# A change to a kernel

A Trainium2 kernel in raw Bass. Each change is traced through the code before it is run; then its result is given, and at the end why.

## The inputs

The reference program's inputs, by name, type and shape:

~~~text
L0_attn_x: float32 [1, 2048, 128]
L0_attn_Wq: float32 [16, 128, 64]
L0_attn_Wk: float32 [16, 128, 64]
L0_attn_Wv: float32 [16, 128, 64]
L0_attn_Wp: float32 [1024, 128]
L0_attn_bp: float32 [128]
L0_attn_rel_table: float32 [33, 16]
L0_ffn_w_gate: float32 [352, 128]
L0_ffn_w_up: float32 [352, 128]
L0_ffn_w_down: float32 [128, 352]
~~~

## The kernel

This version passes the check below. Parts that the changes do not touch are left out, as marked.

~~~python
from contextlib import ExitStack
import concourse.bass as bass
from concourse import mybir
F32 = mybir.dt.float32
F16 = mybir.dt.float16
BF16 = mybir.dt.bfloat16
I32 = mybir.dt.int32
ALU = mybir.AluOpType
ACT = mybir.ActivationFunctionType
AX = mybir.AxisListType
RMAX = bass.bass_isa.ReduceOp.max
P = 128
T = 2048
C = 128
H = 16
D = 64
I = 352
BLOCK = 16
MAX_REL = 16
NT = T // P
NC4 = T // 512
NCH = T // 256
# ... lines 23 to 28 stand in the diff
    _tiles = [(j, 256) for j in range(2 * _c + 1)] + [(2 * _c + 1, 128)]
    for _a in range(0, len(_tiles), 4):
        GROUPS.append((_c, [(j, 256 * n, w) for n, (j, w) in enumerate(_tiles[_a:_a + 4])]))
NG = len(GROUPS)
LAST_GROUP = [max(g for g in range(NG) if GROUPS[g][0] == c) for c in range(NCH)]
def group_columns(g):
    _, tiles = GROUPS[g]
    return tiles[-1][1] + tiles[-1][2]
def band_regions(g):
    c, tiles = GROUPS[g]
# ... lines 39 to 49 left out
    return sum(1 for x in BANDED if x <= g)
# ... lines 51 to 53 left out
    for keys in (256, 128):
        pair = [i for i in tiles if (i + 1) % 4 == keys // P]
# ... lines 56 to 58 left out
NM0 = len(max_items(range(NT // 2)))
MAX_ITEMS = max_items(range(NT // 2)) + max_items(range(NT // 2, NT))
NM = len(MAX_ITEMS)
assert NM % 2 == 0
HI_LAG, LO_LAG, LAG = 1, 2, 4
NR = 4
MAX_AT = 2
SPLIT_SLOT = 12
PEEL = 7
# ... lines 68 to 98 stand in the diff
    return kind, hh, c
def use_before(u, heads):
# ... lines 101 to 109 stand in the diff
        def pb(name, cols):
            return ctx.enter_context(nc.psum_tensor(name, [P, cols], F32))
        def sem(name):
            return ctx.enter_context(nc.semaphore(name))
        st = [pb("scoresT0", 1024), pb("scoresT1", 1024)]
        mx = pb("max_scores", 1024)
        ov = pb("out_acc", 512)
        misc = pb("misc", 512)
# ... lines 118 to 124 stand in the diff
        w_units = sb("w_units", [P, P])
        w_scaled = sb("w_scaled", [P, P])
        w16 = sb("w_parts", [P, 2, 2, P], F16)
        x16 = sb("x_parts", [P, 2, T], F16)
        vs = [sb(f"v_head{p}", [P, NT * VW], F16) for p in range(2)]
        t_hi = sb("qk_hi", [P, T], F16)
        t_lo = sb("qk_lo", [P, T], F16)
# ... lines 132 to 134 left out
        mb = [ops[:, 4 + p, :] for p in (0, 1)]
        sc = [ops[:, 6 + p, :] for p in (0, 1)]
# ... lines 137 to 140 left out
        on = sb("out_pair", [P, NT, P])
# ... lines 142 to 146 left out
        id32 = sb("id32", [P, P])
        id16 = sb("id16", [P, P], F16)
# ... lines 149 to 158 stand in the diff
        wp_sb = sb("wp", [P, H // 2, C])
        bp_sb = sb("bp", [P, C])
        amax = xt[:, late:late + 4 * I // BLOCK]
        qscale = xt[:, late + 4 * I // BLOCK:late + 8 * I // BLOCK]
# ... lines 163 to 167 left out
        xmax, xscale = (sb(n, [P, 4 * C // BLOCK]) for n in ("x_amax", "x_qscale"))
        xinv = xt[:, late + 8 * I // BLOCK:late + 8 * I // BLOCK + 4 * C // BLOCK]
# ... lines 170 to 179 stand in the diff
        qa, qb, res, res2 = (pf[:, 0:1408], pf[:, 1408:2816], pf[:, 2816:3328], pf[:, 3328:3840])
        xa, xbb = of[:, 6144:6656], of[:, 6656:7168]
        hid, hq, xq = hf[:, 0:1408], hf[:, 1408:2816], hf[:, 2816:3328]
        hqt, xqt, yt = of[:, 0:1536], of[:, 1536:2048], of[:, 4096:4608]
        wa, wb = of[:, 0:1024], of[:, 2048:3072]
# ... lines 185 to 205 stand in the diff
        w_place = sem("w_place")
        w_units_ready, x_high, x_low = sem("w_units_ready"), sem("x_high"), sem("x_low")
        w_loaded = [sem("w_loaded0"), sem("w_loaded1")]
        v_loaded = [sem("v_loaded0"), sem("v_loaded1")]
        proj_ready, qk_hi, qk_lo = sem("proj_ready"), sem("qk_hi_done"), sem("qk_lo_done")
        shuf = [sem(f"shuffled{c}") for c in range(2)]
        mx_filled, mx_reduced, m16_ready = sem("mx_filled"), sem("mx_reduced"), sem("m16_ready")
# ... lines 213 to 229 left out
        def load_w(sp, i, h):
            p = h % 2
            for n, w in enumerate((wq, wk)):
                src = w[bass.ds(i * 2 + h, 1), :, :].rearrange("o c d -> (o c) d")
                sp.dma_start(wqk[p][:, D * n:D * n + D], src).then_inc(w_loaded[p], 16)
        def shuffle(sp, i, h, half):
# ... lines 236 to 243 left out
            sp.dma_start(both, t_hi[D:P, cols].rearrange("p (o n) -> p o n", o=1).to_broadcast([D, 2, 1024]))\
                .then_inc(shuf[half], 16)
            for dst, src in ((ma[p][0:D], t_hi[0:D]), (ma[p][D:P], t_hi[0:D]), (sa[p][D:P], t_lo[D:P]),
                             (mb[p][0:D], t_lo[0:D])):
# ... lines 248 to 257 stand in the diff
                if h == 1:
                    sp.wait_ge(proj_ready, NC4)
# ... lines 260 to 264 left out
        def misc_free(pe, i, event):
            kind, h, c = event
            if kind == "proj":
# ... lines 268 to 273 stand in the diff
            p = h % 2
# ... lines 275 to 286 stand in the diff
            pe.wait_ge(shuf[0 if n < NM0 else 1], i * 160 + 80 * (h + 1))
            if h or n >= 2:
                pe.wait_ge(mx_reduced, at(i, h, NM, n - 1))
            bank = mx[:, 512 * (n % 2):512 * (n % 2) + 512]
            for t, key, keys, col in segs:
                end = (t + 1) * P
                own = key <= t * P < key + keys
                beside = not own and key <= t * P - MAX_REL < key + keys
                last = pe.matmul(bank[:, col:col + keys], ma[p][:, t * P:t * P + P], sa[p][:, key:key + keys],
                                 start=True, stop=not (own or beside))
                if own:
                    a = max(key, t * P - MAX_REL) if t else 0
                    b0 = a - (t * P - MAX_REL)
                    last = pe.matmul(bank[:, col + a - key:col + end - key], idb[:],
                                     bias_max[:, bass.ds(i * 2 + h, 1), b0:BAND].rearrange("p o n -> p (o n)"),
                                     start=False, stop=True)
                if beside:
                    a = t * P - MAX_REL
                    last = pe.matmul(bank[:, col + a - key:col + keys], idb[:],
                                     bias_max[:, bass.ds(i * 2 + h, 1), 0:MAX_REL].rearrange("p o n -> p (o n)"),
                                     start=False, stop=True)
            last.then_inc(mx_filled, 1)
        def spread_max(pe, i, h, c):
            pe.wait_ge(m16_ready, at(i, h, 2, c // 2 + 1))
            for n in range(4):
                t = 4 * c + n
                last = pe.matmul(misc[:, P * n:P * n + P], m16[:, t:t + 1].to_broadcast([P, P]), id16[:],
                                 start=True, stop=True)
            last.then_inc(mb_ready, 1)
# ... lines 316 to 328 left out
        def weigh(pe, i, h, g):
# ... lines 330 to 352 left out
            last.then_inc(pv_done, 1)
        def turn_out(pe, i, h, c):
            pe.wait_ge(norm_done, at(i, h, NCH, 2 * c + 2))
            for n in range(4):
                last = pe.transpose(misc[:, P * n:P * n + P], on[:, 4 * c + n, :], id32[:])
            last.then_inc(tr_ready, 1)
        def qk_high(act, i, h, c):
# ... lines 360 to 366 stand in the diff
                v.wait_ge(st_ready, at(i, h - 1, NG, 1))
            v.tensor_copy(mb[h % 2][D:P, 512 * c:512 * c + 512], misc[D:P, 0:512]).then_inc(mb_done, 1)
        def keep_out(v, i, h, c):
            v.wait_ge(tr_ready, i * NC4 + ((h - 1) // 2 * NC4 + c + 1))
            v.tensor_copy(ot(i + (h - 1) // 2)[:, 512 * c:512 * c + 512], misc[:, 0:512]).then_inc(tr_done, 1)
        def add_bands(v, i, h, g):
            v.wait_ge(st_ready, at(i, h, NG, g + 1))
# ... lines 374 to 398 left out
        def split_w(pool, i, h):
            p = h % 2
            w16_free = held(pool, at(i, h - 2, NC4, NC4)) if h >= 2 else 0
            mul = held(pool, at(i, h, 1, 0))
            last = held(pool, at(i, h - 1, 1, 0)) if h >= 2 else 0
            pool.wait_ge(w_loaded[p], i * 32 + (h // 2 + 1) * 32)
            if h >= 2:
                pool.wait_ge(w_low, last)
                pool.wait_ge(proj_ready, w16_free)
            pool.tensor_tensor(w_scaled[:], wqk[p][:], w_units[:], ALU.mult).then_inc(w_mul, 1)
            pool.tensor_tensor(w16[:, p, 0, :], wqk[p][:], w_units[:], ALU.mult).then_inc(w_high, 1)
            pool.wait_ge(w_mul, mul)
            pool.wait_ge(w_high, mul)
            pool.tensor_tensor(w16[:, p, 1, :], w_scaled[:], w16[:, p, 0, :], ALU.subtract).then_inc(w_low, 1)
        def prob_low(pool, i, h, g):
            pool.wait_ge(hi_done, at(i, h, NG, g + 1))
            n = group_columns(g)
            pool.tensor_tensor(pl[g % 4][:, 0:n], pr[:, g % NR, 0:n], ph[g % 4][:, 0:n], ALU.subtract).then_inc(lo_done, 1)
# ... lines 417 to 423 stand in the diff
            v.wait_ge(mx_filled, at(i, h, NM, n + 1))
            keys, a = segs[0][2], 512 * (n % 2)
            flat = mxp[:].rearrange("p t n -> p (t n)")
            if len(segs) == 1:
                dst, src = flat[:, outs[0]:outs[0] + 1], mx[:, a:a + keys]
            else:
                dst = flat[:, outs[0]:outs[1] + 1:outs[1] - outs[0]]
                src = mx[:, a:a + 2 * keys].rearrange("p (s k) -> p s k", k=keys)
            v.tensor_reduce(dst, src, AX.X, ALU.max).then_inc(mx_reduced, 1)
        def max_combine(v, i, h, half):
            rows = slice(NT // 2 * half, NT // 2 * half + NT // 2)
            v.wait_ge(mx_reduced, at(i, h, NM, NM if half else NM0))
            v.tensor_reduce(mxt[:, rows], mxp[:, rows, :], AX.X, ALU.max).then_inc(mxt_ready, 1)
            v.wait_ge(mxt_ready, at(i, h, 2, half + 1))
            if h:
                v.wait_ge(mb_ready, at(i, h - 1, NC4, 2 * half + 2))
            v.tensor_scalar(m16[:, rows], mxt[:, rows], 2.0 ** -21, None, ALU.mult, ALU.max, accum_out=mx_top[:]).then_inc(m16_ready, 1)
# ... lines 441 to 454 left out
        def slot(engine, eng, i, u, begin=0, end=10 ** 9):
# ... lines 456 to 459 left out
            use = bank_use(u, heads)
            items = slot_items(u, heads)
            if engine == "pe":
                if here:
                    scores(eng, i, h, s)
                for head, n in items[:1]:
# ... lines 466 to 472 stand in the diff
                    max_fill(eng, i, head, n)
# ... lines 474 to 481 stand in the diff
                if old(LO_LAG):
                    prob_low(eng, i, *lagged(u, LO_LAG))
                if s == SPLIT_SLOT and h + 2 < heads:
                    split_w(eng, i, h + 2)
            elif engine == "dve":
# ... lines 487 to 493 left out
                for head, n in items[1:]:
                    max_reduce(eng, i, head, n)
                for head, n in items:
# ... lines 497 to 503 stand in the diff
                cols = slice(0, 6 * C) if part == 0 else slice(6 * C, 6 * C + I)
                if part == step == 0:
                    eng.wait_ge(t_in, 16 * 7)
                    eng.wait_ge(st_ready, (H - 1) * NG)
                else:
                    eng.wait_ge(wquant, 10 * part + step)
                fp4_step(eng, wraw[:, cols], wraw[:, cols], wa, wb, cols.stop - cols.start, step).then_inc(wquant, 1)
# ... lines 511 to 522 left out
        def attend(pe, c, bank, first=0, end=H // 2):
# ... lines 524 to 550 left out
        def keep_weights(act, n):
            act.wait_ge(wt_ready, n + 1)
            a = WEIGHT_BANK[n]
            if n < 2:
                act.activation(wgu[:, I * n:I * n + I], mx[:, a:a + I], ACT.Copy).then_inc(wt_done, 1)
            else:
# ... lines 557 to 563 stand in the diff
        def fp4_step(v, src, dst, a, b, n, step):
            scales = amax[:, 0:n // BLOCK], qscale[:, 0:n // BLOCK], qinv[:, 0:n // BLOCK]
# ... lines 566 to 599 left out
        def fp4_multiply(eng, a, dst, scale, n):
            return eng.tensor_tensor(blocks(dst, n), blocks(a, n), wide(scale, n), ALU.mult)
        NH = 2 * I
        def tile_pair(t, k):
# ... lines 604 to 633 stand in the diff
            for n, w in enumerate((w_gate, w_up)):
                for t in range(3):
                    rows = min(P, I - P * t)
                    sp.dma_start(wraw[0:rows, C * (3 * n + t):C * (3 * n + t) + C], w[P * t:P * t + rows, :]).then_inc(t_in, 16)
            sp.dma_start(wraw[:, 6 * C:6 * C + I], w_down).then_inc(t_in, 16)
# ... lines 639 to 642 left out
                sp.wait_ge(fin_rd, c + 1)
                sp.dma_start(o[c], res2.rearrange("p (t c) -> p t c", t=4)).then_inc(out_sem, 16)
# ... lines 645 to 698 stand in the diff
            for c in range(NC4):
                for k in range(2):
# ... lines 701 to 706 left out
                for k in range(2):
                    if k == 0:
                        pool.wait_ge(hr_rd, c + 1)
                    if c:
                        pool.wait_ge(hqt_ps, 2 * c)
# ... lines 712 to 742 stand in the diff
            def root():
                roots[0] += 1
# ... lines 745 to 760 left out
            for c in range(NC4 + 2):
# ... lines 762 to 776 left out
                    silu(c, 3)
                if 0 < c <= NC4:
# ... lines 779 to 824 stand in the diff
            pe.wait_ge(norm_done, H * NCH)
            def turn_y(c):
# ... lines 827 to 854 left out
            for c in range(NC4 + 1):
# ... lines 856 to 874 left out
                if c:
# ... lines 876 to 879 left out
                    for t in range(4):
                        for n in range(3):
                            rows = min(P, I - P * n)
                            last = pe.matmul(ov[:, P * t:P * t + P], hqt[0:rows, 512 * n + P * t:512 * n + P * t + P],
                                             wd[0:rows, n, :], start=(n == 0), stop=(n == 2))
                    last.then_inc(z_ps, 1)
        @block.vector
        def _(v):
            n_links = [0]
            def link(ins):
# ... lines 890 to 981 stand in the diff
            v.wait_ge(pv_done, H * NG)
            norms = [0]
            def norm(src, dst):
                norms[0] += 1
                for t in range(4):
                    last = v.bn_stats(bn[:, t, :], src[:, C * t:C * t + C])
# ... lines 988 to 1044 left out
def kernel(**inputs):
# ... lines 1046 to 1051 left out
    for name in _INS:
        a = _np.ascontiguousarray(inputs[name])
        arrays[f"in_{name}_dram"] = a
        args.append(nc.dram_tensor(f"in_{name}_dram", a.shape, _mybir.dt.from_np(a.dtype), kind="ExternalInput").ap())
    for i, (shape, dtype) in enumerate(_OUTS):
        dt = _mybir.dt.from_np(_np.dtype(dtype))
        args.append(nc.dram_tensor(f"out_{i}_dram", shape, dt, kind="ExternalOutput").ap())
# ... lines 1059 to 1062 left out
~~~

## The check

Each version is built for the chip and then run in the instruction-level simulator with its race detector on. The run must end, and the outputs must be finite and agree with the reference within bounds. A version can fail by a data race, a semaphore race, a deadlock, NaN or inf, wrong values, a read of memory that it has not written, or a refusal by the build. The simulator fills memory that was never written with NaN and refuses most reads of bytes that still belong to an earlier tile. The race detector takes semaphore waits and drains, with what follows from them, as order. Queue order serves between TensorE's matmuls and transposes, except in the row-tile case below; on another engine it does not order a compute instruction's write after an earlier compute instruction's read, whatever the distance. It also counts as data races, when nothing orders them, two engines on one PSUM bank and 32-partition quadrant, reads included; two matmuls from different row tiles of one tiling mode into one bank and quadrant; and two Pool instructions in which different Q7 cores both read or both write the same 16 partitions, the cores being counted from each operand's start partition. Most reads of SBUF or PSUM bytes last written under another tensor's name are refused, padding included.

## Change 1, to the kernel above

~~~diff
--- before.py
+++ after.py
@@ -23,6 +23,8 @@
 BAND = P + MAX_REL
 VW = 2 * D + 2
 BIG = 2.0 ** 100
+MASK = -(2.0 ** 64)
+LINE = 2 * P + MAX_REL
 EPS = 1e-5
 GROUPS = []
 for _c in range(NCH):
@@ -68,31 +70,26 @@
 BANK_USES = {1: ("proj", 1, 3), 4: ("mb", 0, 2), 6: ("mb", 0, 3), 10: ("mb", 1, 0), 11: ("mb", 1, 1),
              14: ("proj", 2, 0), 18: ("proj", 2, 1), 19: ("proj", 2, 2)}
 ODD_USES = {7: ("tr", 0, 0), 13: ("tr", 0, 1), 16: ("tr", 0, 2)}
-EVEN_USES = {5: ("tr", -1, 3)}
+EVEN_USES = {5: ("tr", -1, 3), 7: ("v", 2, 0), 9: ("v", 2, 1), 13: ("v", 2, 2), 16: ("v", 2, 3)}
+FIRST_HEAD = {**BANK_USES, **EVEN_USES, 4: (None, 0, 0), 0: ("proj", 1, 0), 1: ("proj", 1, 1), 2: ("proj", 1, 2),
+              3: ("proj", 1, 3), 5: ("mb", 0, 2), 6: ("mb", 0, 3)}
 ITEM_COUNTS = [2, 1, 2, 1, 1, 2, 2, 2, 2, 3, 2, 2, 1, 2, 2, 2, 1, 2, 2, 2]
 ITEMS_AT = [list(range(sum(ITEM_COUNTS[:k]), sum(ITEM_COUNTS[:k + 1]))) for k in range(NG)]
 assert sum(ITEM_COUNTS) == NM
-PRE_ITEMS = sum(ITEM_COUNTS[:NG - MAX_AT])
+FIRST_COUNTS = [6, 5, 5, 5, 5] + [2] * 5 + [2, 2, 3, 2, 2, 2, 2, 3, 2, 2]
+assert sum(FIRST_COUNTS[:5]) == NM - NM0 and sum(FIRST_COUNTS[5:]) == sum(ITEM_COUNTS[:NG - MAX_AT])
 def slot_items(u, heads):
     h, s = divmod(u, NG)
+    if h == 0:
+        a = sum(FIRST_COUNTS[:s]) + NM0
+        return [divmod(n, NM) for n in range(a, a + FIRST_COUNTS[s])]
     head = h if s < MAX_AT else h + 1
     return [(head, n) for n in ITEMS_AT[(s - MAX_AT) % NG]] if head < heads else []
-FIRST_USES = [("proj", 0, c) for c in range(NC4)] + [("mb", 0, 0), ("mb", 0, 1)] + [("proj", 1, c) for c in range(3)]
-_after = {-1: [("proj", 0, 0)], 1: [("proj", 0, 1)], 5: [("proj", 0, 3)], 3: [("proj", 0, 2), ("scales", 0, 0)], 7: [("x", 0, 0)], 11: [("bias", 0, 0)], 14: [("parts", 0, 0)]}
-for _n in range(PRE_ITEMS):
-    _after.setdefault(12 + _n // 2 if _n < NM0 else 17 + 15 * (_n - NM0) // (PRE_ITEMS - NM0), []).append(("max", 0, _n))
-for _v, _use in ((20, ("mb", 0, 0)), (22, ("mb", 0, 1)), (25, ("proj", 1, 0)), (27, ("proj", 1, 1)), (29, ("proj", 1, 2))):
-    _after.setdefault(_v, []).append(_use)
-PREPARATION = []
-for _n in range(-1, 2 * NT):
-    PREPARATION += ([("v", 0, _n)] if _n >= 0 else []) + _after.get(_n, [])
-assert [e for e in PREPARATION if e[0] in ("proj", "mb")] == FIRST_USES
-assert sum(e[0] == "max" for e in PREPARATION) == PRE_ITEMS
-POOL_V = [n for n in range(2 * NT) if n % 2 or n >= 14]
-DVE_V = [n for n in range(2 * NT) if n not in POOL_V]
+LAST_FIRST_USE = ("mb", 0, 1)
 def bank_use(u, heads=10 ** 9):
     h, s = divmod(u, NG)
-    kind, dh, c = {**BANK_USES, **(ODD_USES if h % 2 else EVEN_USES)}.get(s, (None, 0, 0))
+    uses = FIRST_HEAD if h == 0 else {**BANK_USES, **(ODD_USES if h % 2 else EVEN_USES)}
+    kind, dh, c = uses.get(s, (None, 0, 0))
     hh = h + dh
     if kind is None or hh < 0 or hh >= heads:
         return None
@@ -101,9 +98,9 @@
     u -= 1
     while u >= 0 and not bank_use(u, heads):
         u -= 1
-    return bank_use(u, heads) if u >= 0 else FIRST_USES[-1]
+    return bank_use(u, heads) if u >= 0 else LAST_FIRST_USE
 def layer_kernel(nc, x, wq, wk, wv, wp, bp, rel_table, w_gate, w_up, w_down, out):
-    band_dram = nc.dram_tensor("band_scratch", (2, H, P * (BAND + 1)), F32, kind="Internal").ap()
+    band_dram = nc.dram_tensor("band_scratch", (2, H, LINE), F32, kind="Internal").ap()
     with ExitStack() as ctx:
         def sb(name, shape, dt=F32):
             return ctx.enter_context(nc.sbuf_tensor(name, shape, dt))
@@ -118,7 +115,7 @@
         xb = sb("x_tokens", [P, NT, C])
         xt = sb("x_channels", [P, T])
         vo = sb("v_then_out", [P, H, NT * VW // 2])
-        v16 = vo[:].rearrange("p h n -> p (h n)").bitcast(F16).rearrange("p (h t w) -> p h t w", h=H, w=VW)
+        v16 = vo[:].rearrange("p h n -> p (h n)").bitcast(F16).rearrange("p (n w) -> p n w", w=VW)
         bias_keys = sb("bias_keys", [P, H, BAND])
         bias_max = sb("bias_max", [P, H, BAND], BF16)
         wqk = [sb(f"wqk{p}", [P, P]) for p in range(2)]
@@ -149,10 +146,10 @@
         idb = sb("idb", [P, P], BF16)
         table = sb("table", [P, H])
         pick = sb("pick", [P, 2 * MAX_REL])
-        band_rows = sb("band_rows", [P, 2, BAND + 1])
-        stat = sb("stat", [P, 5])
-        big = sb("largest", [P, 5])
-        k8 = sb("scales", [P, 20])
+        stat = sb("stat", [P, 9])
+        big = sb("largest", [P, 9])
+        k8 = sb("scales", [P, 22])
+        wv16 = sb("wv_parts", [P, 2, H * D], F16)
         wraw, wgu = xt[:, 0:6 * C + I], xt[:, 6 * C + I:6 * C + 3 * I]
         late = 6 * C + 3 * I
         wd = sb("w_down_t", [P, 3, C])
@@ -170,10 +167,11 @@
         s_q = k8[:, 0:1]
         e_scale = k8[:, 1:2]
         f_scale = k8[:, 2:3]
-        s_v = k8[:, 3:4]
-        s_x = k8[:, 12:13]
-        s_p = k8[:, 13:14]
         un_v = k8[:, 4:5]
+        s_p = k8[:, 11:12]
+        tops = k8[:, 12:17]
+        units = k8[:, 17:22]
+        s_x, s_w = units[:, 0:1], units[:, 4:5]
         pf = pr[:].rearrange("p a b -> p (a b)")
         hf = pp[:].rearrange("p a b -> p (a b)").bitcast(F32)
         of = ops[:].rearrange("p a b -> p (a b)").bitcast(F32)
@@ -185,21 +183,22 @@
         bands_in = pf[:, 0:H * BAND]
         wq_all, wv_sb = pf[:, H * BAND:H * BAND + H * D], hf[:, 0:H * D]
         wk_all = vs[1][:].bitcast(F32)[:, 0:H * D]
-        masks = pf[:, H * BAND + H * D:H * BAND + H * D + BAND].bitcast(BF16)
-        mask_q, mask_k = masks[:, 0:BAND], masks[:, BAND:2 * BAND]
-        v_copy = [hf[:, H * D:H * D + 512], hf[:, H * D + 512:H * D + 1024]]
-        v_bank = [st[0][:, 0:512], st[0][:, 512:1024], st[1][:, 0:512], st[1][:, 512:1024], ov[:, 0:512]]
+        band_rows = hf[:, 2048:2048 + 2 * LINE].rearrange("p (s j) -> p s j", s=2)
+        v_bank = [st[0][:, 0:512], st[0][:, 512:1024], st[1][:, 0:512], st[1][:, 512:1024]]
+        first_bank = [mx[:, 0:512], mx[:, 512:1024], ov[:, 0:512], misc[:, 0:512]]
         def ot(pair):
             v = vo[:].rearrange("p (q two) n -> p q (two n)", two=2)
             return v[:, bass.ds(pair, 1), 0:T].rearrange("p q n -> p (q n)")
         x_in, w_in, wv_in, t_in, small_in = sem("x_in"), sem("w_in"), sem("wv_in"), sem("t_in"), sem("small_in")
-        consts = sem("consts")
+        table_in, consts = sem("table_in"), sem("consts")
         xt_ready, xt_done = sem("xt_ready"), sem("xt_done")
         stat_ready, big_ready, scales_ready = sem("stat_ready"), sem("big_ready"), sem("scales_ready")
         band_ps, band_row, band_out, band_in = sem("band_ps"), sem("band_row"), sem("band_out"), sem("band_in")
         bmax_ready, xbp_ready = sem("bmax_ready"), sem("xbp_ready")
         keys_in, bkey_ready, band_done = sem("keys_in"), sem("bkey_ready"), sem("band_done")
-        v_ready, v_hi, v_copied, v_lo, v_lo_pool = (sem(n) for n in ("v_ready", "v_hi", "v_copied", "v_lo", "v_lo_pool"))
+        v_ready, v_hi, v_lo = sem("v_ready"), sem("v_hi"), sem("v_lo")
+        units_ready, f_ready, all_scales = sem("units_ready"), sem("f_ready"), sem("all_scales")
+        wv_high, wv_low = sem("wv_high"), sem("wv_low")
         wquant, wt_ready, wt_done = sem("wquant"), sem("wt_ready"), sem("wt_done")
         dve = sem("dve_chain")
         w_mul, w_high, w_low = sem("w_mul"), sem("w_high"), sem("w_low")
@@ -248,10 +247,11 @@
                 sp.dma_start(dst[:, cols], src[:, cols]).then_inc(shuf[half], 16)
         def load_v(sp, i, h):
             p = h % 2
+            sp.wait_ge(v_lo, NC4 * (i + h // 2 + 1))
             if h >= 2:
                 sp.wait_ge(pv_done, at(i, h - 1, NG, 0))
-            src = v16[:, bass.ds(i * 2 + h, 1), :, :].rearrange("p o t w -> p (o t w)")
-            sp.dma_start(vs[p][:, :], src).then_inc(v_loaded[p], 16)
+            pair = v16[:, NT * (h - p):NT * (h - p) + 2 * NT, :].rearrange("p (t two) w -> p t two w", two=2)
+            sp.dma_start(vs[p][:].rearrange("p (t w) -> p t w", w=VW), pair[:, :, p, :]).then_inc(v_loaded[p], 16)
         def fetch(sp, i, h, more=True):
             shuffle(sp, i, h, 0)
             if more:
@@ -268,6 +268,8 @@
                 pe.wait_ge(qk_lo, at(i, h, NC4, c + 1))
             elif kind == "mb":
                 pe.wait_ge(mb_done, at(i, h, NC4, c + 1))
+            elif kind == "v":
+                pe.wait_ge(v_lo, (i + h // 2) * NC4 + c + 1)
             else:
                 pe.wait_ge(tr_done, i * NC4 + ((h - 1) // 2 * NC4 + c + 1))
         def project(pe, i, h, c):
@@ -275,12 +277,21 @@
             cols = slice(512 * c, 512 * c + 512)
             if h == 0:
                 pe.wait_ge(w_loaded[0], 32)
-                pe.matmul(misc[:, 0:512], wqk[0][:], xt[:, cols], start=True, stop=True).then_inc(proj_ready, 1)
+                pe.matmul(first_bank[c], wqk[0][:], xt[:, cols], start=True, stop=True).then_inc(proj_ready, 1)
                 return
             pe.wait_ge(w_low, at(i, h, 1, 0))
             for n, (a, b) in enumerate(((0, 0), (0, 1), (1, 0))):
                 last = pe.matmul(misc[:, 0:512], w16[:, p, a, :], x16[:, b, cols], start=(n == 0), stop=(n == 2))
             last.then_inc(proj_ready, 1)
+        def project_v(pe, i, h, c, bank=None):
+            bank = misc[:, 0:512] if bank is None else bank
+            q = i + h // 2
+            for n in range(4):
+                t = slice((4 * c + n) * P, (4 * c + n) * P + P)
+                for k, (a, b) in enumerate(((0, 0), (0, 1), (1, 0))):
+                    last = pe.matmul(bank[:, P * n:P * n + P], x16[:, a, t], wv16[:, b, P * q:P * q + P],
+                                     start=(k == 0), stop=(k == 2))
+            last.then_inc(v_ready, 1)
         def max_fill(pe, i, h, n):
             p = h % 2
             segs, _ = MAX_ITEMS[n]
@@ -360,7 +371,22 @@
             act.wait_ge(proj_ready, at(i, h, NC4, c + 1))
             if h:
                 act.wait_ge(shuf[c // 2], i * 160 + 80 * h)
-            act.activation(t_hi[:, 512 * c:512 * c + 512], misc[:, 0:512], ACT.Copy, scale=s_p if h else s_q).then_inc(qk_hi, 1)
+            act.activation(t_hi[:, 512 * c:512 * c + 512], misc[:, 0:512] if h else first_bank[c], ACT.Copy,
+                           scale=s_p if h else s_q).then_inc(qk_hi, 1)
+        V_SCALE = 2.0 ** -15 / C
+        def v_high(act, i, h, c, bank=None):
+            bank = misc[:, 0:512] if bank is None else bank
+            q = i + h // 2
+            act.wait_ge(v_ready, NC4 * q + c + 1)
+            n = 2 * (NT * q + 4 * c)
+            act.activation(v16[:, n:n + 8, 0:D], bank.rearrange("p (n d) -> p n d", d=D), ACT.Copy, scale=V_SCALE).then_inc(v_hi, 1)
+        def v_low(v, i, h, c, bank=None):
+            bank = misc[:, 0:512] if bank is None else bank
+            q = i + h // 2
+            v.wait_ge(v_hi, NC4 * q + c + 1)
+            n = 2 * (NT * q + 4 * c)
+            v.scalar_tensor_tensor(v16[:, n:n + 8, D + 1:2 * D + 1], bank.rearrange("p (n d) -> p n d", d=D), V_SCALE,
+                                   v16[:, n:n + 8, 0:D], ALU.mult, ALU.subtract).then_inc(v_lo, 1)
         def keep_max(v, i, h, c):
             v.wait_ge(mb_ready, at(i, h, NC4, c + 1))
             if h:
@@ -417,7 +443,7 @@
         def qk_low(v, i, h, c):
             v.wait_ge(qk_hi, at(i, h, NC4, c + 1))
             cols = slice(512 * c, 512 * c + 512)
-            v.scalar_tensor_tensor(t_lo[:, cols], misc[:, 0:512], s_p if h else s_q, t_hi[:, cols], ALU.mult, ALU.subtract)\
+            v.scalar_tensor_tensor(t_lo[:, cols], misc[:, 0:512] if h else first_bank[c], s_p if h else s_q, t_hi[:, cols], ALU.mult, ALU.subtract)\
                 .then_inc(qk_lo, 1)
         def max_reduce(v, i, h, n):
             segs, outs = MAX_ITEMS[n]
@@ -466,7 +492,7 @@
                     max_fill(eng, i, head, n)
                 if use:
                     misc_free(eng, i, use_before(u, heads))
-                    {"proj": project, "mb": spread_max, "tr": turn_out}[use[0]](eng, i, use[1], use[2])
+                    {"proj": project, "mb": spread_max, "tr": turn_out, "v": project_v}[use[0]](eng, i, use[1], use[2])
                 if old(LAG):
                     weigh(eng, i, *lagged(u, LAG))
                 for head, n in items[1:]:
@@ -474,8 +500,8 @@
             elif engine == "act":
                 if here:
                     exps(eng, i, h, s)
-                if use and use[0] == "proj":
-                    qk_high(eng, i, use[1], use[2])
+                if use and use[0] in ("proj", "v"):
+                    {"proj": qk_high, "v": v_high}[use[0]](eng, i, use[1], use[2])
                 if old(HI_LAG):
                     prob_high(eng, i, *lagged(u, HI_LAG))
             elif engine == "pool":
@@ -497,7 +523,7 @@
                     if n in (NM0 - 1, NM - 1):
                         max_combine(eng, i, head, n // (NM - 1))
                 if use:
-                    {"proj": qk_low, "mb": keep_max, "tr": keep_out}[use[0]](eng, i, use[1], use[2])
+                    {"proj": qk_low, "mb": keep_max, "tr": keep_out, "v": v_low}[use[0]](eng, i, use[1], use[2])
         def beside_last_head(engine, eng, u):
             if engine == "dve" and NG + 1 <= u < NG + 21:
                 part, step = divmod(u - NG - 1, 10)
@@ -557,7 +583,7 @@
                 act.activation(wd[:, 0:2, :].rearrange("p k c -> p (k c)"), mx[:, a:a + 2 * C], ACT.Copy)
                 act.activation(wd[0:I - 2 * P, 2, :], mx[0:I - 2 * P, a + 2 * C:a + 3 * C], ACT.Copy).then_inc(wt_done, 1)
         def steps(engine, eng):
-            for u in range(H * NG + max(LAG, *EVEN_USES) + 1):
+            for u in range(H * NG + 6):
                 slot(engine, eng, 0, u, begin=0, end=H * NG)
                 if u >= (H - 2) * NG + PEEL:
                     beside_last_head(engine, eng, u - (H - 2) * NG)
@@ -604,30 +630,27 @@
             return t[:, NH * k:NH * k + NH]
         def half_scale(t, k):
             return t[:, NH // BLOCK * k:NH // BLOCK * (k + 1)]
-        CONSTS_1 = 17
+        STAT_SET, PICK_SET, IDS_SET, ROWS_SET, MAX_SET, V_SET = 2, 7, 12, 10, 13, 17
         exp_scale = nc.scalar.alloc_register("exp_scale")
         block = ctx.enter_context(nc.Block())
         @block.sync
         def _(sp):
-            sp.dma_start(xb[:], x[0].rearrange("(t p) c -> p t c", p=P)).then_inc(x_in, 16)
-            sp.dma_start(wq_all.rearrange("c (h d) -> c h d", h=H), wq.rearrange("h c d -> c h d")).then_inc(w_in, 16)
-            sp.dma_start(wk_all.rearrange("c (h d) -> c h d", h=H), wk.rearrange("h c d -> c h d")).then_inc(w_in, 16)
+            for c in range(NC4):
+                tokens = x[0, 512 * c:512 * c + 512].rearrange("(t p) c -> p t c", p=P)
+                sp.dma_start(xb[:, 4 * c:4 * c + 4, :], tokens).then_inc(x_in, 16)
+            load_w(sp, 0, 0)
+            for dst, w in ((wq_all, wq), (wk_all, wk)):
+                sp.dma_start(dst, w.rearrange("h c d -> (h c d)").rearrange("(p n) -> p n", p=P)).then_inc(w_in, 16)
+            sp.wait_ge(band_row, 2)
+            sp.dma_start(band_dram.rearrange("s h j -> h s j"), band_rows[0:H]).then_inc(band_out, 16)
             sp.dma_start(wv_sb.rearrange("c (h d) -> c h d", h=H), wv.rearrange("h c d -> c h d")).then_inc(wv_in, 16)
-            load_w(sp, 0, 0)
             load_w(sp, 0, 1)
-            rows = band_dram.rearrange("s h (p c) -> s h p c", c=BAND + 1)
-            tiles = band_dram[:, :, 0:P * BAND].rearrange("s h (p c) -> s h p c", c=BAND)
-            sp.wait_ge(band_row, 2)
-            for s in (1, 0):
-                src = band_rows[0:H, s:s + 1, :].to_broadcast([H, P, BAND + 1])
-                sp.dma_start(rows[s], src).then_inc(band_out, 16)
-            sp.wait_ge(band_out, 32)
-            sp.dma_start(bands_in.rearrange("p (h c) -> p h c", h=H), tiles[1].rearrange("h p c -> p h c")).then_inc(band_in, 16)
-            sp.dma_start(bias_keys[:], tiles[0].rearrange("h p c -> p h c")).then_inc(keys_in, 16)
+            sp.wait_ge(band_out, 16)
+            for s, dst, done in ((1, bands_in.rearrange("p (h c) -> p h c", h=H), band_in), (0, bias_keys[:], keys_in)):
+                line = bass.AP(tensor=band_dram.tensor, offset=s * H * LINE + P, ap=[[-1, P], [LINE, H], [1, BAND]])
+                sp.dma_start(dst, line).then_inc(done, 16)
             shuffle(sp, 0, 0, 0)
             shuffle(sp, 0, 0, 1)
-            sp.wait_ge(v_lo, len(DVE_V))
-            sp.wait_ge(v_lo_pool, len(POOL_V))
             load_v(sp, 0, 0)
             fetch(sp, 0, 1)
             sp.wait_ge(w_place, 1)
@@ -645,54 +668,40 @@
             sp.wait_ge(out_sem, 16 * NC4)
         @block.gpsimd
         def _(pool):
-            pool.memset(band_rows[:], 0.0).then_inc(consts, 1)
             pool.memset(id32[:], 0.0).then_inc(consts, 1)
-            pool.wait_ge(consts, 2)
+            pool.memset(stat[:], 0.0).then_inc(consts, 1)
+            pool.memset(pick[:], 0.0).then_inc(consts, 1)
+            pool.wait_ge(consts, 3)
             pool.affine_select(out=id32[:], in_=id32[:], compare_op=ALU.not_equal, fill=1.0, base=0,
                                pattern=[[-1, P]], channel_multiplier=1).then_inc(consts, 1)
-            pool.memset(pick[:], 0.0).then_inc(consts, 1)
-            pool.memset(stat[:], 0.0).then_inc(consts, 1)
-            pool.wait_ge(consts, 5)
             pool.affine_select(out=pick[:, 0:MAX_REL], in_=pick[:, 0:MAX_REL], compare_op=ALU.not_equal, fill=1.0,
                                base=-MAX_REL, pattern=[[1, MAX_REL]], channel_multiplier=1).then_inc(consts, 1)
-            pool.wait_ge(consts, 6)
+            pool.wait_ge(consts, 5)
             pool.affine_select(out=pick[:, MAX_REL:], in_=pick[:, MAX_REL:], compare_op=ALU.not_equal, fill=1.0,
                                base=-1, pattern=[[-1, MAX_REL]], channel_multiplier=1).then_inc(consts, 1)
-            pool.wait_ge(consts, 7)
+            pool.wait_ge(consts, 6)
             pool.affine_select(out=pick[:], in_=pick[:], compare_op=ALU.not_equal, fill=-1.0, base=0,
                                pattern=[[0, 2 * MAX_REL]], channel_multiplier=1).then_inc(consts, 1)
+            pool.memset(band_rows[:], 0.0).then_inc(consts, 1)
+            pool.wait_ge(consts, 8)
+            pool.memset(band_rows[:, 0, 0:P], MASK).then_inc(consts, 1)
+            pool.memset(band_rows[:, 1, P + MAX_REL + 1:LINE], MASK).then_inc(consts, 1)
             pool.tensor_copy(idb[:], id32[:]).then_inc(consts, 1)
             pool.tensor_copy(id16[:], id32[:]).then_inc(consts, 1)
-            pool.memset(mask_k, 0.0).then_inc(consts, 1)
-            pool.memset(mask_q, 0.0).then_inc(consts, 1)
-            pool.wait_ge(consts, 12)
-            pool.affine_select(out=mask_k, in_=mask_k, compare_op=ALU.is_ge, fill=-BIG, base=0,
-                               pattern=[[1, BAND]], channel_multiplier=-1).then_inc(consts, 1)
-            pool.affine_select(out=mask_q, in_=mask_q, compare_op=ALU.is_ge, fill=-BIG, base=MAX_REL,
-                               pattern=[[-1, BAND]], channel_multiplier=1).then_inc(consts, 1)
             pool.memset(mxp[:], -BIG).then_inc(consts, 1)
-            pool.memset(v16[:, :, :, D:D + 1], 1.0).then_inc(consts, 1)
-            pool.memset(v16[:, :, :, VW - 1:VW], 0.0).then_inc(consts, 1)
-            pool.wait_ge(stat_ready, 5)
-            pool.partition_all_reduce(big[:], stat[:], P, RMAX).then_inc(big_ready, 1)
-            pool.wait_ge(big_ready, 1)
             for p in range(2):
                 pool.memset(sc[p][D:P, :], -(2.0 ** 15)).then_inc(consts, 1)
+            pool.memset(v16[:, :, D:D + 1], 1.0).then_inc(consts, 1)
+            pool.memset(v16[:, :, VW - 1:VW], 0.0).then_inc(consts, 1)
+            pool.wait_ge(stat_ready, NC4 + 4)
+            pool.partition_all_reduce(big[:], stat[:], P, RMAX).then_inc(big_ready, 1)
+            pool.wait_ge(w_units_ready, 1)
+            split_w(pool, 0, 1)
             pool.wait_ge(xt_ready, NC4)
-            pool.wait_ge(consts, CONSTS_1 + 2)
-            pool.wait_ge(small_in, 48)
+            pool.wait_ge(small_in, 32)
             pool.tensor_tensor(xb[:], xb[:], bp_sb[:].rearrange("p (o c) -> p o c", o=1).to_broadcast([P, NT, C]),
                                ALU.add).then_inc(xbp_ready, 1)
-            for k, n in enumerate(POOL_V):
-                if k == 6:
-                    pool.wait_ge(w_units_ready, 1)
-                    split_w(pool, 0, 1)
-                t, half = divmod(n, 2)
-                heads = slice(8 * half, 8 * half + 8)
-                pool.wait_ge(v_copied, k + 1)
-                pool.tensor_tensor(v16[:, heads, t, D + 1:2 * D + 1], v_copy[k % 2].rearrange("p (h d) -> p h d", d=D),
-                                   v16[:, heads, t, 0:D], ALU.subtract).then_inc(v_lo_pool, 1)
-            pool.wait_ge(v_ready, 2 * NT)
+            pool.wait_ge(proj_ready, NC4)
             pool.wait_ge(x_low, 1)
             pool.memset(wraw, 0.0).then_inc(w_place, 1)
             steps("pool", pool)
@@ -712,31 +721,29 @@
                     fp4_multiply(pool, tile_pair(qa, k), tile_pair(hq, k), half_scale(qscale, k), NH).then_inc(hq_rd, 1)
         @block.scalar
         def _(act):
-            act.dma_start(table[0:2 * MAX_REL + 1, :], rel_table).then_inc(small_in, 16)
+            act.dma_start(table[0:2 * MAX_REL + 1, :], rel_table).then_inc(table_in, 16)
+            for c in range(NC4):
+                act.wait_ge(xt_ready, c + 1)
+                act.activation(xt[:, 512 * c:512 * c + 512], st[c % 2][:, 0:512], ACT.Copy).then_inc(xt_done, 1)
             act.dma_start(bp_sb[:], bp.rearrange("(o c) -> o c", o=1).to_broadcast([P, C])).then_inc(small_in, 16)
             act.dma_start(wp_sb[:], wp.rearrange("(q p) c -> p q c", p=P)).then_inc(small_in, 16)
-            for c in range(NC4):
-                act.wait_ge(xt_ready, c + 1)
-                act.activation(xt[:, 512 * c:512 * c + 512], st[c % 2][:, 0:512], ACT.Copy).then_inc(xt_done, 1)
             act.wait_ge(scales_ready, 1)
-            for kind, h, n in PREPARATION:
-                if kind == "proj":
-                    qk_high(act, 0, h, n)
-                elif kind == "x":
-                    act.wait_ge(w_units_ready, 1)
-                    act.activation(x16[:, 0, :], xt[:], ACT.Copy, scale=s_x).then_inc(x_high, 1)
-                elif kind == "v":
-                    t, half = divmod(n, 2)
-                    act.wait_ge(v_ready, n + 1)
-                    if n == 0:
-                        act.wait_ge(consts, CONSTS_1)
-                    act.activation(v16[:, 8 * half:8 * half + 8, t, 0:D],
-                                   v_bank[n % 5].rearrange("p (h d) -> p h d", d=D), ACT.Copy, scale=s_v).then_inc(v_hi, 1)
-                    if n in POOL_V:
-                        k = POOL_V.index(n)
-                        if k >= 2:
-                            act.wait_ge(v_lo_pool, k - 1)
-                        act.activation(v_copy[k % 2], v_bank[n % 5], ACT.Copy, scale=s_v).then_inc(v_copied, 1)
+            for c in range(NC4):
+                qk_high(act, 0, 0, c)
+            act.wait_ge(units_ready, 1)
+            act.activation(x16[:, 0, :], xt[:], ACT.Copy, scale=s_x).then_inc(x_high, 1)
+            act.activation(wv16[:, 0, :], wv_sb, ACT.Copy, scale=s_w).then_inc(wv_high, 1)
+            act.wait_ge(f_ready, 1)
+            act.wait_ge(band_in, 16)
+            act.activation(bias_max[:].rearrange("p h c -> p (h c)"), bands_in, ACT.Copy, scale=f_scale).then_inc(bmax_ready, 1)
+            for c in range(NC4):
+                if c == 0:
+                    act.wait_ge(consts, V_SET)
+                v_high(act, 0, 0, c, v_bank[c])
+            act.wait_ge(keys_in, 16)
+            keys = bias_keys[:].rearrange("p h c -> p (h c)")
+            act.activation(keys, keys, ACT.Copy, scale=f_scale).then_inc(bkey_ready, 1)
+            act.wait_ge(all_scales, 1)
             act.reg_load(exp_scale, k8[0:1, 1:2].bitcast(I32))
             steps("act", act)
             roots = [0]
@@ -779,46 +786,35 @@
                     keep_hid(c - 1, 1)
         @block.tensor
         def _(pe):
-            pe.wait_ge(consts, 3)
-            pe.wait_ge(x_in, 16)
-            for c in range(NC4):
+            pe.wait_ge(consts, PICK_SET)
+            pe.wait_ge(table_in, 16)
+            pe.matmul(misc[0:H, 0:2 * MAX_REL], table[0:2 * MAX_REL + 1, :], pick[0:2 * MAX_REL + 1, :],
+                      start=True, stop=True).then_inc(band_ps, 1)
+            for c in range(NC4):
+                pe.wait_ge(x_in, 16 * c + 16)
                 if c >= 2:
                     pe.wait_ge(xt_done, c - 1)
                 for n in range(4):
                     last = pe.transpose(st[c % 2][:, P * n:P * n + P], xb[:, 4 * c + n, :], id32[:])
                 last.then_inc(xt_ready, 1)
-            pe.wait_ge(consts, 8)
-            pe.wait_ge(small_in, 48)
-            pe.matmul(misc[0:H, 0:2 * MAX_REL], table[0:2 * MAX_REL + 1, :], pick[0:2 * MAX_REL + 1, :],
-                      start=True, stop=True).then_inc(band_ps, 1)
-            pe.wait_ge(xt_done, NC4)
-            pe.wait_ge(wv_in, 16)
             pe.wait_ge(band_row, 2)
-            last_use = None
-            for kind, h, n in PREPARATION:
-                if kind == "v":
-                    t, half = divmod(n, 2)
-                    if n >= 5:
-                        if n - 5 in POOL_V:
-                            pe.wait_ge(v_copied, POOL_V.index(n - 5) + 1)
-                        else:
-                            pe.wait_ge(v_lo, DVE_V.index(n - 5) + 1)
-                    pe.matmul(v_bank[n % 5], xt[:, P * t:P * t + P], wv_sb[:, 512 * half:512 * half + 512],
-                              start=True, stop=True).then_inc(v_ready, 1)
-                elif kind == "max":
-                    if n == 0:
-                        pe.wait_ge(bmax_ready, 1)
-                    max_fill(pe, 0, h, n)
-                elif kind in ("proj", "mb"):
-                    if kind == "proj" and h == 1 and n == 0:
-                        pe.wait_ge(x_low, 1)
-                    if last_use:
-                        misc_free(pe, 0, last_use)
-                    last_use = (kind, h, n)
-                    {"proj": project, "mb": spread_max}[kind](pe, 0, h, n)
-            pe.wait_ge(consts, CONSTS_1 + 2)
-            pe.wait_ge(v_lo, len(DVE_V))
-            pe.wait_ge(v_copied, len(POOL_V))
+            for c in range(NC4):
+                pe.wait_ge(xt_done, c + 1)
+                project(pe, 0, 0, c)
+            pe.wait_ge(x_low, 1)
+            pe.wait_ge(wv_low, 1)
+            for c in range(NC4):
+                project_v(pe, 0, 0, c, v_bank[c])
+            pe.wait_ge(consts, IDS_SET)
+            pe.wait_ge(bmax_ready, 1)
+            pe.wait_ge(qk_lo, NC4)
+            for n in range(NM0):
+                max_fill(pe, 0, 0, n)
+            for c in range(2):
+                if c:
+                    misc_free(pe, 0, ("mb", 0, c - 1))
+                spread_max(pe, 0, 0, c)
+            pe.wait_ge(v_lo, NC4)
             steps("pe", pe)
             pe.wait_ge(exp_done, H * NG)
             pe.wait_ge(tr_done, H // 2 * NC4)
@@ -890,92 +886,64 @@
                 n_links[0] += 1
                 ins.then_inc(dve, 1)
                 v.wait_ge(dve, n_links[0])
-            v.wait_ge(consts, 5)
-            v.wait_ge(x_in, 16)
-            v.tensor_reduce(stat[:, 0:1], xb[:].rearrange("p t c -> p (t c)"), AX.X, ALU.max,
-                            apply_absolute_value=True).then_inc(stat_ready, 1)
-            v.wait_ge(small_in, 48)
-            v.tensor_reduce(stat[0:2 * MAX_REL + 1, 3:4], table[0:2 * MAX_REL + 1, :], AX.X, ALU.max,
-                            apply_absolute_value=True).then_inc(stat_ready, 1)
+            v.wait_ge(consts, ROWS_SET)
             v.wait_ge(band_ps, 1)
             for n in range(2):
-                v.tensor_copy(band_rows[0:H, n, n:n + MAX_REL], misc[0:H, MAX_REL * n:MAX_REL * n + MAX_REL]).then_inc(band_row, 1)
+                v.tensor_copy(band_rows[0:H, n, P + n:P + n + MAX_REL], misc[0:H, MAX_REL * n:MAX_REL * n + MAX_REL])\
+                    .then_inc(band_row, 1)
+            v.tensor_reduce(stat[0:2 * MAX_REL + 1, 7:8], table[0:2 * MAX_REL + 1, :], AX.X, ALU.max,
+                            apply_absolute_value=True).then_inc(stat_ready, 1)
+            for c in range(NC4):
+                v.wait_ge(x_in, 16 * c + 16)
+                v.tensor_reduce(stat[:, c:c + 1], xb[:, 4 * c:4 * c + 4, :].rearrange("p t c -> p (t c)"), AX.X, ALU.max,
+                                apply_absolute_value=True).then_inc(stat_ready, 1)
             v.wait_ge(w_in, 32)
-            v.tensor_reduce(stat[:, 1:2], wq_all, AX.X, ALU.max, apply_absolute_value=True).then_inc(stat_ready, 1)
-            v.tensor_reduce(stat[:, 2:3], wk_all, AX.X, ALU.max, apply_absolute_value=True).then_inc(stat_ready, 1)
+            v.tensor_reduce(stat[:, 5:6], wq_all, AX.X, ALU.max, apply_absolute_value=True).then_inc(stat_ready, 1)
+            v.tensor_reduce(stat[:, 6:7], wk_all, AX.X, ALU.max, apply_absolute_value=True).then_inc(stat_ready, 1)
             v.wait_ge(wv_in, 16)
-            v.tensor_reduce(stat[:, 4:5], wv_sb, AX.X, ALU.max, apply_absolute_value=True).then_inc(stat_ready, 1)
+            v.tensor_reduce(stat[:, 8:9], wv_sb, AX.X, ALU.max, apply_absolute_value=True).then_inc(stat_ready, 1)
             v.wait_ge(big_ready, 1)
             floor, bound, inv = k8[:, 5:6], k8[:, 6:8], k8[:, 8:10]
-            link(v.tensor_scalar(floor, big[:, 3:4], 2.0 / C, 1.0 / C, ALU.mult, ALU.max))
-            link(v.scalar_tensor_tensor(bound[:, 0:1], big[:, 1:2], big[:, 0:1], floor, ALU.mult, ALU.max))
-            link(v.scalar_tensor_tensor(bound[:, 1:2], big[:, 2:3], big[:, 0:1], floor, ALU.mult, ALU.max))
+            top_x, top_v = tops[:, 0:1], tops[:, 4:5]
+            link(v.tensor_reduce(big[:, 4:5], big[:, 0:4], AX.X, ALU.max))
+            link(v.tensor_scalar(tops, big[:, 4:9], 1e-30, None, ALU.max))
+            link(v.tensor_scalar(floor, tops[:, 3:4], 2.0 / C, 1.0 / C, ALU.mult, ALU.max))
+            link(v.scalar_tensor_tensor(bound, tops[:, 1:3], top_x, floor.to_broadcast([P, 2]), ALU.mult, ALU.max))
             link(v.reciprocal(inv, bound))
             link(v.tensor_scalar(s_q[0:D], inv[0:D, 0:1], 2.0 ** 15 / C, None, ALU.mult))
             link(v.tensor_scalar(s_q[D:P], inv[D:P, 1:2], 2.0 ** 15 / C, None, ALU.mult))
+            v.sem_inc(scales_ready, 1)
+            link(v.reciprocal(units, tops))
+            link(v.tensor_scalar(units, units, 2.0 ** 15, None, ALU.mult))
+            v.sem_inc(units_ready, 1)
+            link(v.scalar_tensor_tensor(f_scale, inv[:, 0:1], D ** 0.5 * (2.0 ** 15 / C) ** 2, inv[:, 1:2],
+                                        ALU.mult, ALU.mult))
+            v.sem_inc(f_ready, 1)
             link(v.scalar_tensor_tensor(e_scale, bound[:, 0:1], D ** -0.5 * (C / 2.0 ** 15) ** 2, bound[:, 1:2],
                                         ALU.mult, ALU.mult))
-            link(v.scalar_tensor_tensor(f_scale, inv[:, 0:1], D ** 0.5 * (2.0 ** 15 / C) ** 2, inv[:, 1:2],
-                                        ALU.mult, ALU.mult))
-            vb, vi = k8[:, 10:11], k8[:, 11:12]
-            link(v.scalar_tensor_tensor(vb, big[:, 4:5], 1.0, big[:, 0:1], ALU.mult, ALU.mult))
-            link(v.tensor_scalar(vb, vb, 1e-30, None, ALU.max))
-            link(v.tensor_scalar(un_v, vb, C / 2.0 ** 15, None, ALU.mult))
-            link(v.reciprocal(vi, vb))
-            v.tensor_scalar(s_v, vi, 2.0 ** 15 / C, None, ALU.mult).then_inc(scales_ready, 1)
-            v.wait_ge(scales_ready, 1)
-            def part_scales():
-                tops, units = k8[:, 14:17], k8[:, 17:20]
-                link(v.tensor_scalar(tops, big[:, 0:3], 1e-30, None, ALU.max))
-                link(v.reciprocal(units, tops))
-                link(v.tensor_scalar(units, units, 2.0 ** 15, None, ALU.mult))
-                link(v.tensor_scalar(s_x, units[:, 0:1], 1.0, None, ALU.mult))
-                for n in range(2):
-                    link(v.tensor_scalar(w_units[:, D * n:D * n + D], pick[:, 0:1].to_broadcast([P, D]), 0.0, units[:, n + 1:n + 2],
-                                         ALU.mult, ALU.add))
-                    link(v.scalar_tensor_tensor(s_p[D * n:D * n + D], tops[D * n:D * n + D, n + 1:n + 2], 2.0 ** -30,
-                                                tops[D * n:D * n + D, 0:1], ALU.mult, ALU.mult))
-                link(v.tensor_tensor(s_p, s_p, s_q, ALU.mult))
-                v.sem_inc(w_units_ready, 1)
-            def bias_to_keys(v):
-                v.wait_ge(keys_in, 16)
-                v.scalar_tensor_tensor(bias_keys[:], bias_keys[:], f_scale,
-                                       mask_k.rearrange("p (o c) -> p o c", o=1).to_broadcast([P, H, BAND]),
-                                       ALU.mult, ALU.add).then_inc(bkey_ready, 1)
-            V_DELAY = 2
-            def v_low_parts(n):
-                t, half = divmod(n, 2)
-                v.wait_ge(consts, CONSTS_1)
-                v.wait_ge(v_hi, n + 1)
-                heads = slice(8 * half, 8 * half + 8)
-                v.scalar_tensor_tensor(v16[:, heads, t, D + 1:2 * D + 1], v_bank[n % 5].rearrange("p (h d) -> p h d", d=D),
-                                       s_v, v16[:, heads, t, 0:D], ALU.mult, ALU.subtract).then_inc(v_lo, 1)
-            for kind, h, n in PREPARATION:
-                if kind == "proj":
-                    qk_low(v, 0, h, n)
-                elif kind == "scales":
-                    part_scales()
-                elif kind == "x":
-                    v.wait_ge(x_high, 1)
-                    v.scalar_tensor_tensor(x16[:, 1, :], xt[:], s_x, x16[:, 0, :], ALU.mult, ALU.subtract).then_inc(x_low, 1)
-                elif kind == "bias":
-                    v.wait_ge(band_in, 16)
-                    v.wait_ge(consts, 14)
-                    v.scalar_tensor_tensor(bias_max[:], bands_in.rearrange("p (h c) -> p h c", h=H), f_scale,
-                                           mask_q.rearrange("p (o c) -> p o c", o=1).to_broadcast([P, H, BAND]),
-                                           ALU.mult, ALU.add).then_inc(bmax_ready, 1)
-                elif kind == "parts":
-                    bias_to_keys(v)
-                elif kind == "mb":
-                    keep_max(v, 0, h, n)
-                elif kind == "max":
-                    if n == 0:
-                        v.wait_ge(consts, 15)
-                    max_reduce(v, 0, h, n)
-                    if n == NM0 - 1:
-                        max_combine(v, 0, h, 0)
-                elif kind == "v" and n - V_DELAY in DVE_V:
-                    v_low_parts(n - V_DELAY)
+            link(v.scalar_tensor_tensor(un_v, top_x, C / 2.0 ** 15, top_v, ALU.mult, ALU.mult))
+            for n in range(2):
+                link(v.tensor_scalar(w_units[:, D * n:D * n + D], pick[:, 0:1].to_broadcast([P, D]), 0.0, units[:, n + 1:n + 2],
+                                     ALU.mult, ALU.add))
+                link(v.scalar_tensor_tensor(s_p[D * n:D * n + D], tops[D * n:D * n + D, n + 1:n + 2], 2.0 ** -30,
+                                            tops[D * n:D * n + D, 0:1], ALU.mult, ALU.mult))
+            link(v.tensor_tensor(s_p, s_p, s_q, ALU.mult))
+            v.sem_inc(w_units_ready, 1)
+            v.sem_inc(all_scales, 1)
+            for c in range(NC4):
+                qk_low(v, 0, 0, c)
+            v.wait_ge(x_high, 1)
+            v.scalar_tensor_tensor(x16[:, 1, :], xt[:], s_x, x16[:, 0, :], ALU.mult, ALU.subtract).then_inc(x_low, 1)
+            v.wait_ge(wv_high, 1)
+            v.scalar_tensor_tensor(wv16[:, 1, :], wv_sb, s_w, wv16[:, 0, :], ALU.mult, ALU.subtract).then_inc(wv_low, 1)
+            v.wait_ge(consts, V_SET)
+            for c in range(NC4):
+                v_low(v, 0, 0, c, v_bank[c])
+            for n in range(NM0):
+                max_reduce(v, 0, 0, n)
+            max_combine(v, 0, 0, 0)
+            for c in range(2):
+                keep_max(v, 0, 0, c)
             v.wait_ge(bkey_ready, 1)
             steps("dve", v)
             v.wait_ge(tr_done, H // 2 * NC4)
~~~

### Trace

1. The diff in order, without judgement.
 - New `MASK`, `LINE` = 272. `EVEN_USES` gains four "v" uses of `misc`; `FIRST_HEAD` and `FIRST_COUNTS` replace `PREPARATION`.
 - `band_dram` becomes (2, 16, 272). `v16` is reindexed over (pair, tile, head parity). `stat`, `big` and `k8` grow, `wv16` is new, and `band_rows` moves into `hf`.
 - `v_bank` has four banks and `first_bank` is new. Semaphores are split (`table_in`, `units_ready`, `f_ready`, `all_scales`, `wv_high`, `wv_low`).
 - `load_v`, `misc_free`, `project`, `project_v`, `v_high`, `v_low` and slot dispatch change.
 - SP chunks x into four loads and reads the bands through a negative-step access pattern.
 - Pool's constants are reordered. Its V work goes, and so do the waits around the `sc` memsets.
 - ACT, PE and DVE get straight-line prologues.

2. Do the item counts agree? Tiles 0-7 give 6 full items, one paired 128, one paired 256 and two single 384s, so `NM0` = 10. Tiles 8-15 give 22 + 4 = 26, so `NM` = 36. `FIRST_COUNTS[:5]` = 6+5+5+5+5 = 26. The rest sum to 10+22 = 32, which equals `ITEM_COUNTS[:18]`. Slot 0 runs items 10-15, slot 4 ends at 35, slot 5 starts head 1, and slot 19 ends at head 1's item 31. Head 1's slot 0 takes `ITEMS_AT[18]`, which starts at 32. Closed.

3. Can the `misc` schedule stall? Head 0 runs proj(1,0..3) in slots 0-3, mb(0,2) in 5, mb(0,3) in 6, v in 7, 9, 13 and 16. In slot 1 PE waits for `qk_lo` of proj(1,0). DVE issues that at the end of slot 0, after reducing six items that PE has already filled. mb(0,2) needs `m16_ready` 2, produced by DVE in slot 4. Head 1's item 9 falls in slot 9, before mb(1,0) in slot 10. No cycle shows.

4. Are V's layout and scale right? `project_v` fills columns 128n with two heads of 64. `v_high` writes rows 2*(16q+4c) to +8, so tile t and parity p land at 32q+2t+p. `load_v` reads `16*(h-p)` plus 2t+p, the same rows. The parts carry 2^15/top each and `V_SCALE` is 2^-15/128; `un_v` = top_x*top_v*128/2^15 is the inverse. `load_v` waits for `v_lo` at 4*(q+1), which also covers DVE's earlier read of `wk_all` inside `vs[1]`. Closed.

5. Do the bands keep their values? The pattern reads index 128 + c - p, from 1 to 271, inside 272. With s=0, c < p meets `MASK`, as `mask_k` did. With s=1, c-p >= 17 meets `MASK`, as `mask_q` did. `f_scale` is at most 2^33, so the mask reaches -2^97, which is finite. SP waits for `band_out` 16 before reading the DRAM. The negative partition step is on the DRAM side; the Trainium skill does not say that it is refused.

6. Are the PSUM banks freed? Project c=0,1,2,3 uses both halves of `mx`, `ov` and `misc`; PE waits `band_row` 2 before that and `qk_lo` 4 before `max_fill`. V uses the four halves of `st` after `xt_done` 4, and steps begin after `v_lo` 4. ACT reads each bank before DVE through `v_hi`. Closed.

7. Do the scale waits line up? `stat_ready` gets 1 + 4 + 2 + 1 = 8 = `NC4 + 4`. DVE waits `consts` 10, past the `stat` memset at 2. Every `sem_inc` follows a `link` that waits. `x16` and `wv16` exist before PE through `x_low` and `wv_low`. Closed.

8. `consts` by hand: id32 1, stat 2, pick 3, selects 4, 5, 6 and 7, band_rows 8, masks 9 and 10, idb 11, id16 12, mxp 13, sc 14 and 15, v16 16 and 17. The names 2, 7, 10, 12, 13 and 17 agree. DVE passes 17 before `v_low`, so PE's `v_lo` wait covers the `sc` constants. The values are visible to their readers.

9. Space: `wv16` adds 4096 bytes per partition and `band_rows` frees 1160. Too many allocations are in left-out lines to form the total.

10. The remaining question is Pool against itself. The new order is `pool.memset(mxp[:], -BIG)`, then `pool.memset(sc[p][D:P, :], -(2.0 ** 15))` twice, then `pool.memset(v16[:, :, D:D + 1], 1.0)`. The `mxp` memset starts at partition 0, so core 4 writes partitions 64-79. The `sc` memset starts at partition D = 64. Counted from that start, core 0 writes 64-79, core 1 writes 80-95 and so on. Different Q7 cores therefore write the same 16-partition blocks.

11. Does anything order them? The last Pool wait before `mxp` is `pool.wait_ge(consts, 8)`, and the next one is `pool.wait_ge(stat_ready, NC4 + 4)`, after both `v16` memsets. No wait stands between `mxp` (13) and `sc` (14), nor between `sc` (15) and `v16` (16). The Trainium skill's GPSIMD page says that consecutive Pool instructions are no barrier between the cores, and that each core starts the next instruction when its own share is finished. The check counts two such Pool writes as a data race, by partitions and cores.

12. What did the removed lines supply? Before the `sc` memsets stood `pool.wait_ge(big_ready, 1)`, on the Pool reduce that followed all the starts at 0. After them came `pool.wait_ge(consts, CONSTS_1 + 2)`, before the next Pool operation. Both fences are gone around the moved block. The bytes of `mxp`, `sc` and `v16` differ, so values would survive in ordinary execution, but the stated rule names the partitions rather than shared bytes.

13. Weighing: counts, banks, bands and V indices close. The unfenced Pool memsets starting at 64 between memsets starting at 0 occur on every schedule, early in the prologue. The negative-step pattern and the space total are only open possibilities. The forecast is a data race among Pool's constant writes.

Verdict before the run: it fails with a data race (chance of passing: 20 in 100).

### Result

The version was refused by the build.

~~~text
ValueError: I-66: neuron-cc cannot compile the DMA traced at kernel.py:651. Its source access pattern on band_scratch is [[-1, 128], [272, 16], [1, 144]] ([step, count] in elements, after Bass reshaped it to match the other side), starting at element 4480. Dim 0 has a step of -1, and only a later dim may step backwards through DRAM. Issue one DMA for each step of dim 0, or copy in forward order and reorder afterwards (a matmul with a flipped identity reverses the partitions of finite values).
  line 1028, in kernel: r = _run(nc, [arrays], core_ids=[0])
~~~

## Trying a fix

The message names the source `[[-1, 128], [272, 16], [1, 144]]` starting at element 4480 = 1 * 16 * 272 + 128, the `s = 1` read. `[-1, P]` in `line = bass.AP(...)`, new in this change, makes dim 0 step backwards; the `s = 0` read has the same step. Step 5 left that open. A repair must yield index 128 + c - p with a forward dim 0. Storing P copies of each line does so: copy p starts at 272p, so the index becomes 271p + 128 + c, step `LINE - 1`. Reversing the line instead would change `pick`, the masks and the copies, and step the last dim backwards. Steps 10 to 12 found a second fault, the unfenced Pool memsets at different start partitions; waits for 13 and 15 on `consts` restore that order.

~~~diff
--- before.py
+++ after.py
@@ -101,5 +101,5 @@
     return bank_use(u, heads) if u >= 0 else LAST_FIRST_USE
 def layer_kernel(nc, x, wq, wk, wv, wp, bp, rel_table, w_gate, w_up, w_down, out):
-    band_dram = nc.dram_tensor("band_scratch", (2, H, LINE), F32, kind="Internal").ap()
+    band_dram = nc.dram_tensor("band_scratch", (2, H, P * LINE), F32, kind="Internal").ap()
     with ExitStack() as ctx:
         def sb(name, shape, dt=F32):
@@ -643,10 +643,14 @@
                 sp.dma_start(dst, w.rearrange("h c d -> (h c d)").rearrange("(p n) -> p n", p=P)).then_inc(w_in, 16)
             sp.wait_ge(band_row, 2)
-            sp.dma_start(band_dram.rearrange("s h j -> h s j"), band_rows[0:H]).then_inc(band_out, 16)
+            copies = band_dram.rearrange("s h (p j) -> s h p j", j=LINE)
+            for s in (1, 0):
+                src = band_rows[0:H, s:s + 1, :].to_broadcast([H, P, LINE])
+                sp.dma_start(copies[s], src).then_inc(band_out, 16)
             sp.dma_start(wv_sb.rearrange("c (h d) -> c h d", h=H), wv.rearrange("h c d -> c h d")).then_inc(wv_in, 16)
             load_w(sp, 0, 1)
-            sp.wait_ge(band_out, 16)
+            sp.wait_ge(band_out, 32)
             for s, dst, done in ((1, bands_in.rearrange("p (h c) -> p h c", h=H), band_in), (0, bias_keys[:], keys_in)):
-                line = bass.AP(tensor=band_dram.tensor, offset=s * H * LINE + P, ap=[[-1, P], [LINE, H], [1, BAND]])
+                line = bass.AP(tensor=band_dram.tensor, offset=s * H * P * LINE + P,
+                               ap=[[LINE - 1, P], [P * LINE, H], [1, BAND]])
                 sp.dma_start(dst, line).then_inc(done, 16)
             shuffle(sp, 0, 0, 0)
@@ -690,6 +694,8 @@
             pool.tensor_copy(id16[:], id32[:]).then_inc(consts, 1)
             pool.memset(mxp[:], -BIG).then_inc(consts, 1)
+            pool.wait_ge(consts, 13)
             for p in range(2):
                 pool.memset(sc[p][D:P, :], -(2.0 ** 15)).then_inc(consts, 1)
+            pool.wait_ge(consts, 15)
             pool.memset(v16[:, :, D:D + 1], 1.0).then_inc(consts, 1)
             pool.memset(v16[:, :, VW - 1:VW], 0.0).then_inc(consts, 1)
~~~

Every step of the read is now positive. Its largest index per head is 127 * 271 + 128 + 143 = 34688, below 34816, and every element read lies in a written copy. `band_out` reaches 32 before either read. The Pool waits name counts that earlier Pool instructions alone produce, so they cannot stall, and later counts stay. The open risks are the SBUF total, which left-out lines hide, and a race or stall in the new prologue; a pass is more likely than not. Chance of passing: 66 in 100.

The patched version failed with a semaphore race.

~~~text
SemaphoreRace: PE (I-3564) waits for semaphore $100 x_in >= 16, which can be met by SP (I-52) (incremented it to 16) and also by SP (I-55) (incremented it to 64): on hardware the wait may pass after either.
~~~

### A second try, on top of the first

The build refusal is gone, and this fault, which it hid, now shows; the first patch does not touch `x_in`. The change split the load of `xb` into four DMAs that all add 16 to `x_in`, issued with no wait between them, so the total is 64. PE and DVE wait for 16, 32, 48 and 64 in turn. Each DMA's 16 is made of increments from engines that finish independently, so increments of a later chunk can help fill 16 before chunk 0 has landed: the message pairs I-52 at 16 with I-55 at 64 on PE's first wait. DVE's waits carry the same slip. Each chunk needs a count of its own, which four semaphores supply while the loads stay overlapped. `w_in`, `small_in` and `band_out` are waited for at their full totals.

~~~diff
--- before.py
+++ after.py
@@ -190,5 +190,6 @@
             v = vo[:].rearrange("p (q two) n -> p q (two n)", two=2)
             return v[:, bass.ds(pair, 1), 0:T].rearrange("p q n -> p (q n)")
-        x_in, w_in, wv_in, t_in, small_in = sem("x_in"), sem("w_in"), sem("wv_in"), sem("t_in"), sem("small_in")
+        x_in = [sem(f"x_in{c}") for c in range(NC4)]
+        w_in, wv_in, t_in, small_in = sem("w_in"), sem("wv_in"), sem("t_in"), sem("small_in")
         table_in, consts = sem("table_in"), sem("consts")
         xt_ready, xt_done = sem("xt_ready"), sem("xt_done")
@@ -638,5 +639,5 @@
             for c in range(NC4):
                 tokens = x[0, 512 * c:512 * c + 512].rearrange("(t p) c -> p t c", p=P)
-                sp.dma_start(xb[:, 4 * c:4 * c + 4, :], tokens).then_inc(x_in, 16)
+                sp.dma_start(xb[:, 4 * c:4 * c + 4, :], tokens).then_inc(x_in[c], 16)
             load_w(sp, 0, 0)
             for dst, w in ((wq_all, wq), (wk_all, wk)):
@@ -798,5 +799,5 @@
                       start=True, stop=True).then_inc(band_ps, 1)
             for c in range(NC4):
-                pe.wait_ge(x_in, 16 * c + 16)
+                pe.wait_ge(x_in[c], 16)
                 if c >= 2:
                     pe.wait_ge(xt_done, c - 1)
@@ -901,5 +902,5 @@
                             apply_absolute_value=True).then_inc(stat_ready, 1)
             for c in range(NC4):
-                v.wait_ge(x_in, 16 * c + 16)
+                v.wait_ge(x_in[c], 16)
                 v.tensor_reduce(stat[:, c:c + 1], xb[:, 4 * c:4 * c + 4, :].rearrange("p t c -> p (t c)"), AX.X, ALU.max,
                                 apply_absolute_value=True).then_inc(stat_ready, 1)
~~~

Each `x_in[c]` now has one DMA as its only source, and 16 is its full count, so no other DMA can meet the wait. PE and DVE still pass all four chunks, so the later order on `xb` through `xt_ready` and `stat_ready` holds. A left-out use of `x_in` would break, and a race or stall later in the new prologue may still be hidden; a pass remains somewhat more likely. Chance of passing: 68 in 100.

The patched version passed the check.

The pass confirms that the forward read and four `x_in` counts clear both messages. It does not prove the Pool waits, which no run tested alone, and the patched version was not run on a chip. The patch cures the fault but gives up the small scratch: 1114112 elements against 8704. A reversed line need not "change `pick`": the halves of `misc` already stand in opposite orders.

## Why change 1 failed

The message gives the deciding rule: only a later dim may step backwards through DRAM, so the fault is dim 0's sign, not the range of the indices. Before the change, SP wrote P copies of each row of `BAND + 1` and read them back through forward views of width `BAND`, so the skew came from the difference of two widths and no step was negative.

The second run adds a rule that the Trainium skill's DMA page also carries: while several DMAs in flight share a semaphore, only the full total shows that a given one has landed. Before the change one DMA filled `xb`, so `x_in` at 16 was that total.

On a chip. The build refuses this version, so no program exists and nothing reaches a chip.

The trace in hindsight. Step 5 met the deciding line, wrote "The negative partition step is on the DRAM side" and moved on without settling whether the build accepts that step. Step 13 counted the bands as closed and kept the pattern only as an open possibility. The printed `[[-1, P], ...]` showed a new operand form, where the old code loaded through ordinary rearranged views. A build refusal deserved to rank first, since the build precedes any race.

Steps 10 to 12 named a second fault by the check's own rule. The patched version has waits on `consts` between those memsets, but they went in before any run reached the race detector, so no run shows that race.

Step 7 tallied `stat_ready` and passed over the waits on `x_in` beside it. Four x loads shared that semaphore, and the run of the first try reported a semaphore race on PE's first wait. DVE's `v.wait_ge(x_in, 16 * c + 16)` had the same form. Counting how many DMAs can be in flight on each semaphore would have found it.

To carry over. When a change hand-builds a DRAM access pattern for a DMA, check the sign of the step in dim 0: by this message the build refuses a backward step there, whatever the index bounds and values say. When it splits one load into several on one semaphore, check each wait below the full total: an increment that the wait does not count must be ordered after the wait, or after the increments that it counts.
